# A change to a kernel

A Trainium2 kernel in raw Bass. Each change is traced through the code before it is run; then its result is given, and at the end why.

## The inputs

The reference program's inputs, by name, type and shape:

~~~text
L0_attn_hidden_states: float32 [8, 256, 256]
L0_attn_Wq: float32 [2048, 256]
L0_attn_Wk: float32 [2048, 256]
L0_attn_Wv: float32 [2048, 256]
L0_attn_Wg: float32 [2048, 256]
L0_attn_Wo: float32 [256, 2048]
L0_attn_Ws1: float32 [16, 256]
L0_attn_Ws2: float32 [1024, 16]
L0_attn_bs2: float32 [1024]
L0_attn_g_norm_weight: float32 [128]
L0_ffn_gate_W_packed: int32 [2048, 128]
L0_ffn_gate_scales: float32 [2048, 8]
L0_ffn_up_W_packed: int32 [2048, 128]
L0_ffn_up_scales: float32 [2048, 8]
L0_ffn_down_W_packed: int32 [256, 1024]
L0_ffn_down_scales: float32 [256, 64]
~~~

## The kernel

This version passes the check below. Parts that the changes do not touch are left out, as marked.

~~~python
from contextlib import ExitStack
import numpy as np
import concourse.bass as bass
from concourse import mybir
F32 = mybir.dt.float32
F32R = mybir.dt.float32r
F16 = mybir.dt.float16
I32 = mybir.dt.int32
ALU = mybir.AluOpType
ACT = mybir.ActivationFunctionType
AX_X = mybir.AxisListType.X
P = 128
B, T, D = 8, 256, 256
H, DK, DV, M = 16, 128, 128, 64
RANK = 16
MLP = 2048
HP = H // 2
BP = B // 2
TOK = 2 * T
KT = D // P
NT = TOK // P
NF = MLP // HP
EPS = 1e-5
CLAMP = 32.0
SCALE = DK ** -0.5
GELU_A, GELU_C = 0.044715, 0.7978845608028654
STEPS = HP * BP
GROUP = 32
SLOT_K = 3 * GROUP
WARM = 24
W_VG, W_QK, W_GU, W_OD = range(4)
def build(nc, x, w_qkvg, w_packed, w_scaled, w_slot, w_slot1, g_norm, rope_tab, out):
    with ExitStack() as ctx:
        def sb(name, shape, dt=F32):
            return ctx.enter_context(nc.sbuf_tensor(name, shape, dt))
        def sem(name):
            return ctx.enter_context(nc.semaphore(name))
# ... lines 38 to 57 left out
        ident = sb("ident", [P, P])
        esT = [sb(f"esT{i}", [P, TOK]) for i in range(2)]
        enzT = [sb(f"enzT{i}", [P, TOK]) for i in range(2)]
        esJ = sb("esJ", [P, NT, P])
# ... lines 62 to 66 left out
        G = [sb(f"G{i}", [P, NT * 256]) for i in range(2)]
# ... lines 68 to 95 left out
        bank = [ctx.enter_context(nc.psum_tensor(f"bank{i}", [P, 512], F32)) for i in range(8)]
        pj = bank[0:4]
        sc = bank[4:6]
        rg = bank[6:8]
        x_in = [sem(f"x_in{i}") for i in range(BP)]
# ... lines 101 to 112 left out
        ogT_hi, ff_sq, ff_tanh, inter_hi = sem("ogT_hi"), sem("ff_sq"), sem("ff_tanh"), sem("inter_hi")
        swapped, es_ready, J_ready, w_hi = sem("swapped"), sem("es_ready"), sem("J_ready"), sem("w_hi")
        xh_done, h1_done, ws1_hi = sem("xh_done"), sem("h1_done"), sem("ws1_hi")
        A_diag, W_diag, G_ready, okz_done, mx_done = (
            sem("A_diag"), sem("W_diag"), sem("G_ready"), sem("okz_done"), sem("mx_done"))
# ... lines 118 to 124 left out
        code_step = sem("code_step")
        ws2_lo, h1_lo = sem("ws2_lo"), sem("h1_lo")
        bn_done, mv_done, var_done, xn_done, xl_done = (
            sem("bn_done"), sem("mv_done"), sem("var_done"), sem("xn_done"), sem("xl_done"))
# ... lines 129 to 144 left out
        def wait(eng, s, value):
            if not isinstance(value, int) or value > 0:
                eng.wait_ge(s, value)
        def tokens(bp, tile=None):
            return slice(bp * TOK, (bp + 1) * TOK) if tile is None else slice(
                bp * TOK + tile * P, bp * TOK + (tile + 1) * P)
        def last_bank(h, part):
            return (sc, rg)[part][h]
        def each_stage(eng, stage):
            for hp in range(HP):
                for bp in range(BP):
                    stage(hp, bp, hp == bp == 0, hp == HP - 1 and bp == BP - 1)
        def three(pe, dst, stat, mov, start, stop):
            pe.matmul(dst, stat[0], mov[0], start=start, stop=False)
            pe.matmul(dst, stat[0], mov[1], start=False, stop=False)
            return pe.matmul(dst, stat[1], mov[0], start=False, stop=stop)
# ... lines 161 to 163 left out
            def load_x(bp):
                sp.dma_start(acc[:, bp * NT:(bp + 1) * NT, :],
                             x_rows[:, bp * NT:(bp + 1) * NT, :]).then_inc(x_in[bp], 16)
# ... lines 167 to 196 left out
        def _(pe):
            def project_vg(n, bp, hp, i, free):
                if i == 0:
                    wait(pe, w_lo, 4 * hp + W_VG + 1)
                if free:
                    pe.wait_ge(ff_gelu if i % 2 == 0 else inter_done, 2 * (n - 1) + i // 2 + 1)
                for k in range(KT):
                    mm = three(pe, pj[i][:, :], [a[:, k, tokens(bp, i)] for a in xhl],
                               [w[:, k, :] for w in wvg], k == 0, k == KT - 1)
                mm.then_inc(vg_full, 1)
            def project_qk(n, bp, hp, i):
# ... lines 208 to 213 left out
                mm.then_inc(qk_full, 1)
            def mlp_up(st, bp, hp, i):
                if i == 0:
                    wait(pe, w_lo, 4 * hp + W_GU + 1)
                pe.wait_ge(cos_done, 4 * st + i + 1)
                col = (i % 2 * 2 + i // 2) * P
                for k in range(KT):
                    mm = three(pe, pj[i][:, :], [w[:, k, col:col + P] for w in wgu],
                               [a[:, k, tokens(bp)] for a in xhl], k == 0, k == KT - 1)
                mm.then_inc(ffn_full, 1)
            def slot_scores(n, bp, hp):
                if bp == 0:
                    pe.wait_ge(ws2_lo, 4 * hp + 4)
                pe.matmul(sc[0][:, :] if n is not None else rg[0][:, :],
                          ws2[:, :], h1[:, bp, :], start=True, stop=True).then_inc(S_full, 1)
            def slot_transpose(dst, src):
                for i in range(NT):
                    mm = pe.transpose(dst[:, i * P:(i + 1) * P], src[:, i * P:(i + 1) * P], ident[:, :])
                mm.then_inc(E_full, 1)
            def scores(st, bp, i, hp):
                h, b = i // 2, i % 2
                if b == 0:
                    pe.wait_ge(roped, 4 * st + 2 * h + 2)
                dst = sc[b]
                t0 = b * T
                pe.matmul(dst[:, 0:T], qkT[:, 2 * h + 1, t0:t0 + P], qkT[:, 2 * h, t0:t0 + T],
                          start=True, stop=True)
                pe.matmul(dst[:, T:T + P], qkT[:, 2 * h + 1, t0 + P:t0 + T], qkT[:, 2 * h, t0 + P:t0 + T],
                          start=True, stop=True).then_inc(A_full, 1)
# ... lines 243 to 254 left out
            def slot_rows(st):
                pe.wait_ge(okz_done, st + 1)
                pe.wait_ge(state_off, st + 1)
                dst = sc[1]
                for i in range(NT):
                    mm = pe.transpose(dst[:, i * P:(i + 1) * P], okz[:, i * P:(i + 1) * P], ident[:, :])
                mm.then_inc(K_full, 1)
            def slot_weights(st, bp):
                for i in range(NT):
                    t = slice(i * P, (i + 1) * P)
                    for h in range(2):
                        g = slice(h * M, (h + 1) * M)
                        mm = pe.matmul(sc[h][:, t], esT[bp % 2][g, t], qe[g, t], start=True, stop=True)
                mm.then_inc(W_full, 1)
            def slot_states(st, bp):
                pe.wait_ge(v_ready, 4 * st + 4)
                for b in range(2):
                    for h in range(2):
                        m = slice(h * M, (h + 1) * M)
                        mm = pe.matmul(sc[1][m, b * DV:(b + 1) * DV], esJ[:, 2 * b, m],
                                       vS[bp % 2][:, 2 * b, h * DV:(h + 1) * DV], start=True, stop=True)
                mm.then_inc(state_full, 1)
# ... lines 277 to 292 left out
            def gated_transpose(done):
                for h in range(2):
                    pe.wait_ge(og_done, 2 * done - 1 + h)
                    for i in range(NT):
                        mm = pe.transpose(rg[h][:, i * P:(i + 1) * P],
                                          og[:, i * 256 + h * DV:i * 256 + (h + 1) * DV], ident[:, :])
                    mm.then_inc(ogT_full, 1)
            def outputs(done, b, hp, free_okz):
# ... lines 301 to 307 left out
                for tt in range(2):
                    cols = slice((2 * b + tt) * P, (2 * b + tt + 1) * P)
                    for s in range(4):
                        src = ogT if s < 2 else inter
                        mm = three(pe, rg[1 - b][:, tt * D:(tt + 1) * D],
                                   [src[u][s % 2][:, cols] for u in range(2)],
# ... lines 314 to 322 left out
            def last_outputs(i, units):
                cols = slice(i * P, (i + 1) * P)
                for s in units:
                    src = ogT if s < 2 else inter
                    if s < 2:
                        pe.wait_ge(last_hi, 2 * s + i // 2 + 1)
# ... lines 329 to 333 left out
            def transpose_x(bp, k, dst):
                if bp < 2:
                    pe.wait_ge(xn_done, bp + 1)
                else:
                    pe.wait_ge(xn_act, bp - 1)
                for i in range(NT):
                    mm = pe.transpose(dst[:, i * P:(i + 1) * P], xn[bp][:, i, k::KT], ident[:, :])
                mm.then_inc(xT_full, 1)
            def x_split(n):
                pe.wait_ge(xh_done, n)
                pe.wait_ge(xl_done, n)
            def slot_inner(bp, dst):
                x_split(KT * (bp + 1))
                for k in range(KT):
                    mm = three(pe, dst[:, :], [w[:, k, :] for w in ws1_s],
                               [a[:, k, tokens(bp)] for a in xhl], k == 0, k == KT - 1)
                mm.then_inc(h1_full, 1)
            pe.wait_ge(ident_set, 1)
            for i in range(WARM):
                pe.matmul(pj[3][:, 0:P], ident[:, :], ident[:, :], start=True, stop=True)
            for k in range(KT):
                transpose_x(0, k, rg[k])
            for i in range(NT):
                for k in range(KT):
                    if i == 0:
                        x_split(k + 1)
                        pe.wait_ge(w_lo if k else vg0_lo, 1)
                    mm = three(pe, pj[i][:, :], [a[:, k, tokens(0, i)] for a in xhl],
                               [w[:, k, :] for w in wvg], k == 0, k == KT - 1)
                mm.then_inc(vg_full, 1)
            pe.wait_ge(ws1_lo, 1)
            slot_inner(0, rg[0])
            project_qk(0, 0, 0, 0)
            project_qk(0, 0, 0, 1)
            transpose_x(1, 0, rg[1])
            transpose_x(1, 1, sc[0])
            project_qk(0, 0, 0, 2)
            project_qk(0, 0, 0, 3)
            pe.wait_ge(h1_done, 2)
            pe.wait_ge(h1_lo, 1)
            slot_scores(None, 0, 0)
            slot_inner(1, sc[1])
            def stage(hp, bp, first, last):
                st = 4 * hp + bp
                nbp = (bp + 1) % BP
                nhp = hp + 1 if bp == BP - 1 else hp
                php = hp - 1 if bp == 0 else hp
                prep = st + 2 if st < 2 else None
                if first:
                    mlp_up(st, bp, hp, 0)
                    mlp_up(st, bp, hp, 1)
                for i in (0, 1):
                    if first and i == 1:
                        pe.wait_ge(h1_done, 4)
                        pe.wait_ge(h1_lo, 2)
                    if not first:
                        pe.wait_ge(W_diag, 2 * st - 1 + i)
                    scores(st, bp, i, hp)
                if first:
                    mlp_up(st, bp, hp, 2)
                else:
                    mlp_up(st, bp, hp, 0)
                    mlp_up(st, bp, hp, 1)
                for i in (2, 3):
                    pe.wait_ge(A_off, 4 * st + i - 1)
                    scores(st, bp, i, hp)
                if not first:
                    mlp_up(st, bp, hp, 2)
                mlp_up(st, bp, hp, 3)
                if first:
                    pe.wait_ge(es_ready, 1)
                    slot_transpose(rg[0], esT[0])
                if not first:
                    gated_transpose(st)
                if not last:
                    pe.wait_ge(A_off, 4 * st + 3)
                    slot_scores(st, nbp, nhp)
                if not last:
                    project_vg(st + 1, nbp, nhp, 0, True)
                if not last:
                    project_vg(st + 1, nbp, nhp, 1, True)
                if not first:
                    pe.wait_ge(ogT_hi, 2 * st - 1)
                    pe.wait_ge(ogT_lo, 2 * st - 1)
                slot_reads(st)
                slot_states(st, bp)
                if not first:
                    outputs(st, 0, php, None)
                if not last:
                    project_vg(st + 1, nbp, nhp, 2, True)
                if prep:
                    pe.wait_ge(clip_done, st + 2)
                    transpose_x(prep, 0, sc[0])
                slot_rows(st)
                if prep:
                    x_split(KT * prep + 1)
                    transpose_x(prep, 1, sc[0])
                if not first:
                    outputs(st, 1, php, st + 1)
                if not last:
                    project_vg(st + 1, nbp, nhp, 3, True)
                pe.wait_ge(p_ready, st + 1)
                if not first:
                    pe.wait_ge(acc_done, 2 * st - 1)
                for i in range(NT):
                    mm = pe.transpose(rg[1][:, i * P:(i + 1) * P], sm[:, i * P:(i + 1) * P], ident[:, :])
                mm.then_inc(pT_full, 1)
                if not last:
                    project_qk(st + 1, nbp, nhp, 0)
                if prep:
                    slot_inner(prep, sc[0])
                if not last:
                    project_qk(st + 1, nbp, nhp, 1)
                if not last:
                    project_qk(st + 1, nbp, nhp, 2)
                pe.wait_ge(qe_ready, st + 1)
                if not last:
                    pe.wait_ge(es_ready, st + 2)
                    slot_transpose(rg[1], esT[nbp % 2])
                    pe.wait_ge(clip_done, st + 2)
                if prep:
                    pe.wait_ge(h1_done, 2 * prep + 2)
                    pe.wait_ge(h1_lo, prep + 1)
                slot_weights(st, bp)
                carried(st, last)
                if last:
                    pe.wait_ge(inter_done, 2 * STEPS)
                    pe.wait_ge(inter_lo, 2 * STEPS)
                    last_outputs(0, (2, 3))
                    last_outputs(1, (2, 3))
                if not last:
                    project_qk(st + 1, nbp, nhp, 3)
                values(st, bp, 0)
                values(st, bp, 1)
            each_stage(pe, stage)
# ... lines 469 to 475 left out
        def _(act):
            def split_hi(hp, which):
                if which == W_VG:
                    wait(act, vg_full, 16 * hp)
                    act.wait_ge(raw_in, 16 * hp + 16)
                    dst, src = wvg[0][:, :, :], raw_k[:, :, 512:1024]
                elif which == W_QK:
                    wait(act, qk_full, 16 * hp)
                    act.wait_ge(raw_in, 16 * hp + 16)
                    dst, src = wqk[0][:, :, :], raw_k[:, :, 0:512]
                elif which == W_GU:
                    wait(act, ffn_full, 16 * hp)
                    act.wait_ge(mlp_w, 2 * hp + 2)
                    dst, src = wgu[0][:, :, :], mlp_raw
                else:
                    wait(act, out_full, 8 * hp)
                    act.wait_ge(out_w, hp + 1)
                    act.wait_ge(down_w, 2 * hp + 2)
                    dst, src = wod[0][:, :, :].rearrange("p s c -> p (s c)"), od_raw
                act.activation(dst, src, ACT.Copy).then_inc(w_hi, 1)
            def prepare_scales(hp):
                act.wait_ge(scaled_in, 16 * hp + 16)
                act.activation(scaled[:, 0:512], scaled[:, 0:512], ACT.Copy, scale=2.0 ** 14)
                act.activation(scaled[:, 512:768], scaled[:, 512:768], ACT.Copy, scale=2.0 ** 13).then_inc(scales_set, 1)
            def prepare_out(hp):
                act.wait_ge(w_lo, 4 * hp + W_QK + 1)
                act.activation(od_raw[:, 0:512], scaled[:, 768:1280], ACT.Copy, scale=gn[:, 0:1]).then_inc(out_w, 1)
            def split_slot(hp):
                wait(act, S_full, BP * hp)
                act.wait_ge(ws2_in, 16 * hp + 16)
                act.activation(ws2[:, :], ws2_raw[:, :], ACT.Copy).then_inc(ws2_hi, 1)
            def copy_v(n, par, i):
                act.wait_ge(vg_full, 4 * n + i + 1)
                if i == 0:
                    wait(act, o_full, 2 * (n - 1))
                act.activation(vS[par][:, i, :], pj[i][:, 0:256], ACT.Copy).then_inc(v_ready, 1)
                wait(act, G_ready, 4 * n + i - 1)
                act.activation(th[i % 2][:, :], pj[i][:, 256:512], ACT.Tanh, scale=0.5).then_inc(gtanh, 1)
            def swap_halves(n, i):
                act.wait_ge(qk_full, 4 * n + i + 1)
                wait(act, roped, 4 * n + i - 1)
                act.activation(xs[i % 2][0:64, :], pj[i][64:128, :], ACT.Copy)
                act.activation(xs[i % 2][64:128, :], pj[i][0:64, :], ACT.Copy).then_inc(swapped, 1)
            def slot_exp(n, par):
                act.wait_ge(clip_done, n + 1)
                act.activation(esT[par][:, :], esT[par][:, :], ACT.Exp).then_inc(es_ready, 1)
            def copy_J(n, src):
                act.wait_ge(E_full, n + 1)
                wait(act, ok_full, n)
                act.activation(esJ[:, :, :].rearrange("p n m -> p (n m)"), src, ACT.Copy).then_inc(J_ready, 1)
            def softmax_exp(st):
                act.wait_ge(mx_done, st + 1)
                wait(act, pT_full, st)
                wait(act, rs_done, st)
                src = sc[1]
                for g in range(8):
                    c = slice(g * M, (g + 1) * M)
                    ins = act.activation(sm[:, c], src[:, c], ACT.Exp, bias=mx[:, g:g + 1], accum_out=ssum[:, g:g + 1])
                ins.then_inc(p_ready, 1)
            def off_diagonal(st, i):
                act.wait_ge(A_diag, 4 * st + i + 1)
                act.activation(At[i][:, 1, :], sc[i % 2][:, P:2 * P], ACT.Copy, scale=SCALE).then_inc(A_off, 1)
            def copy_state(st):
                act.wait_ge(state_full, st + 1)
                act.activation(state[:, :, :].rearrange("p b d -> p (b d)"), sc[1][:, 0:2 * DV],
                               ACT.Copy).then_inc(state_off, 1)
            def square_o(st, h):
# ... lines 543 to 548 left out
            def gated_hi(done, h):
                act.wait_ge(ogT_full, 2 * (done - 1) + h + 1)
                wait(act, out_full, 2 * (done - 1))
                act.activation(ogT[0][h][:, :], rg[h][:, :], ACT.Copy).then_inc(ogT_hi, 1)
            def gate_square(st, e):
                act.wait_ge(ffn_full, 4 * st + 2 * e + 1)
                wait(act, inter_done, 2 * (st - 1) + e + 1)
                act.activation(ffa[e][:, :], pj[2 * e][:, :], ACT.Square,
                               scale=GELU_A ** 0.5).then_inc(ff_sq, 1)
            def gate_tanh(st, e):
                act.wait_ge(ff_arg, 2 * st + e + 1)
                act.activation(ffb[e][:, :], ffb[e][:, :], ACT.Tanh, scale=GELU_C).then_inc(ff_tanh, 1)
            def hidden_hi(st, e):
                act.wait_ge(inter_done, 2 * st + e + 1)
                wait(act, out_full, 2 * st)
                act.activation(inter[0][e][:, :], ffb[e][:, :], ACT.Copy).then_inc(inter_hi, 1)
            def x_hi(bp, k, src):
                act.wait_ge(xT_full, KT * bp + k + 1)
                act.activation(xh[:, k, tokens(bp)], src[:, :], ACT.Copy).then_inc(xh_done, 1)
            def x_scale_act(bp):
                act.wait_ge(xnb_done, bp - 1)
                if bp == 3:
                    act.wait_ge(xT_full, KT * bp)
                for i in range(NT):
                    ins = act.activation(xn[bp][:, i, :], acc[:, bp * NT + i, :], ACT.Identity,
                                         bias=xnb[:, i:i + 1], scale=xrs[:, i:i + 1])
                ins.then_inc(xn_act, 1)
            def inner_copy(bp, src):
                act.wait_ge(h1_full, bp + 1)
                for g in range(2):
                    rows = slice(g * GROUP, g * GROUP + RANK)
                    act.activation(h1[rows, bp, :], src[rows, :], ACT.Copy).then_inc(h1_done, 1)
            act.wait_ge(raw0_in, 16)
            act.activation(wvg[0][:, 0, :], raw_k[:, 0, 512:1024], ACT.Copy).then_inc(vg0_hi, 1)
            act.activation(wvg[0][:, 1, :], raw_k[:, 1, 512:1024], ACT.Copy).then_inc(w_hi, 1)
            x_hi(0, 0, rg[0])
            x_hi(0, 1, rg[1])
            split_hi(0, W_QK)
            act.wait_ge(ws1_in, 16)
            for k in range(KT):
                ins = act.activation(ws1_s[0][:, k, :], ws1[:, k, :], ACT.Copy)
            ins.then_inc(ws1_hi, 1)
            copy_v(0, 0, 0)
            copy_v(0, 0, 1)
            prepare_scales(0)
            split_slot(0)
            copy_v(0, 0, 2)
            copy_v(0, 0, 3)
            act.wait_ge(const_set, 4)
            inner_copy(0, rg[0])
            swap_halves(0, 0)
            swap_halves(0, 1)
            split_hi(0, W_GU)
            x_hi(1, 0, rg[1])
            x_hi(1, 1, sc[0])
            swap_halves(0, 2)
            swap_halves(0, 3)
            inner_copy(1, sc[1])
            def stage(hp, bp, first, last):
                st = 4 * hp + bp
                npar = (bp + 1) % 2
                more = hp < HP - 1
                prep = st + 2 if st < 2 else None
                if first:
                    gate_square(st, 0)
                off_diagonal(st, 0)
                off_diagonal(st, 1)
                if not first:
                    gate_square(st, 0)
                gate_tanh(st, 0)
                if first:
                    slot_exp(0, 0)
                if bp == 1:
                    split_hi(hp, W_OD)
                if bp == 0 and not first:
                    prepare_out(hp)
                if bp == 2 and more:
                    prepare_scales(hp + 1)
                if bp == 3 and more:
                    split_hi(hp + 1, W_VG)
                off_diagonal(st, 2)
                if bp == 3 and more:
                    split_hi(hp + 1, W_QK)
                off_diagonal(st, 3)
                gate_square(st, 1)
                if first:
                    x_scale_act(prep)
                if not first:
                    gated_hi(st, 0)
                    gated_hi(st, 1)
                gate_tanh(st, 1)
                if first:
                    copy_J(0, rg[0][:, :])
                if not last:
                    slot_exp(st + 1, npar)
                    copy_v(st + 1, npar, 0)
                    copy_v(st + 1, npar, 1)
                copy_state(st)
                if bp == 3 and more:
                    split_hi(hp + 1, W_GU)
                if st == 1:
                    x_scale_act(prep)
                if first:
                    act.wait_ge(const_in, 32)
                    act.activation(gn[:, :], gn[:, :], ACT.Copy, scale=0.5).then_inc(gn_half, 1)
                    act.wait_ge(gn_half, 1)
                    prepare_out(0)
                if prep:
                    x_hi(prep, 0, sc[0])
                    x_hi(prep, 1, sc[0])
                if last:
                    hidden_hi(st, 0)
                    hidden_hi(st, 1)
                softmax_exp(st)
                if not last:
                    copy_v(st + 1, npar, 2)
                    copy_v(st + 1, npar, 3)
                    hidden_hi(st, 0)
                    hidden_hi(st, 1)
                if not last:
                    swap_halves(st + 1, 0)
                if prep:
                    inner_copy(prep, sc[0])
                if not last:
                    swap_halves(st + 1, 1)
                if bp == 2 and more:
                    split_slot(hp + 1)
                if not last:
                    copy_J(st + 1, rg[1][:, :])
                    swap_halves(st + 1, 2)
                    swap_halves(st + 1, 3)
                square_o(st, 0)
                square_o(st, 1)
            each_stage(act, stage)
            for h in range(2):
                for p in range(2):
                    act.wait_ge(ogT_full, 2 * (STEPS - 1) + 2 * h + p + 1)
                    act.activation(ogT[0][h][:, p * 256:(p + 1) * 256], last_bank(h, p)[:, 0:256],
                                   ACT.Copy).then_inc(last_hi, 1)
        @block.vector
        def _(dve):
            cos = rope[:, 0, :].unsqueeze(1).to_broadcast([P, 2, T])
            sin = rope[:, 1, :].unsqueeze(1).to_broadcast([P, 2, T])
            def two(ap):
                return ap.rearrange("p (b t) -> p b t", b=2)
            def score_diagonal(st, i):
                dve.wait_ge(A_full, 4 * st + i + 1)
                wait(dve, ok_full, st)
                src = sc[i % 2][:, 0:3 * P].rearrange("p (n t) -> p n t", n=3)
                dve.tensor_tensor(At[i][:, 0:3:2, :], src[:, 0:3:2, :], mask_a[:, :, :], ALU.mult).then_inc(A_diag, 1)
            def weight_diagonal(st, h):
                dve.wait_ge(W_full, st + 1)
                wait(dve, o_full, 2 * st)
                src = sc[h][:, :].rearrange("p (n t) -> p n t", n=NT)
                mask = mask_w[:, 0, :].unsqueeze(1).to_broadcast([P, NT, P])
                dve.tensor_tensor(Wt[h][:, :, :], src, mask, ALU.mult).then_inc(W_diag, 1)
            def norm_arg(done):
                dve.wait_ge(ms_done, 2 * done)
                dve.wait_ge(rs2_done, done)
                wait(dve, mse_done, done - 1)
                dve.tensor_tensor(msn[:, :], ms[:, :], rs2[:, :], ALU.mult).then_inc(msn_done, 1)
                dve.wait_ge(msn_done, done)
                wait(dve, pow_done, done - 1)
                dve.tensor_scalar(mse[:, :], msn[:, :], 1.0 / DV, EPS, ALU.mult, ALU.add).then_inc(mse_done, 1)
            def gate_scale(done):
                dve.wait_ge(pow_done, done)
                wait(dve, og_done, 2 * (done - 1))
                dve.tensor_tensor(scal[:, :], rstd[:, :], rs[:, :], ALU.mult).then_inc(scal_done, 1)
                dve.wait_ge(scal_done, done)
                wait(dve, ogT_full, 2 * (done - 1))
            def gate_o(par, h):
                for i in range(NT):
                    c = slice(i * 256 + h * DV, i * 256 + (h + 1) * DV)
                    ins = dve.scalar_tensor_tensor(
                        out=og[:, c], in0=rg[h][:, i * DV:(i + 1) * DV], scalar=scal[:, 2 * i + h:2 * i + h + 1],
                        in1=G[par][:, c], op0=ALU.mult, op1=ALU.mult)
                ins.then_inc(og_done, 1)
            def gated_lo(done, h):
                dve.wait_ge(ogT_hi, 2 * (done - 1) + h + 1)
                wait(dve, out_full, 2 * (done - 1))
                dve.tensor_tensor(ogT[1][h][:, :], rg[h][:, :], ogT[0][h][:, :].bitcast(F32),
                                  ALU.subtract).then_inc(ogT_lo, 1)
            def clip(n, par, src):
                dve.wait_ge(S_full, n + 1)
                wait(dve, W_full, n - 1)
                wait(dve, scan_done, 2 * (n - 1))
                dve.tensor_scalar(esT[par][:, :], src, CLAMP, -CLAMP, ALU.min, ALU.max).then_inc(clip_done, 1)
            def gate_g(n, par, i):
                dve.wait_ge(gtanh, 4 * n + i + 1)
                if i == 0:
                    wait(dve, og_done, 2 * (n - 1))
                dve.scalar_tensor_tensor(out=G[par][:, i * 256:(i + 1) * 256], in0=th[i % 2][:, :], scalar=1.0,
                                         in1=pj[i][:, 256:512], op0=ALU.add, op1=ALU.mult).then_inc(G_ready, 1)
            def cumulate(n, par):
                dve.wait_ge(es_ready, n + 1)
                wait(dve, qe_ready, n - 1)
                for b in range(2):
                    c = slice(b * T, (b + 1) * T)
                    dve.tensor_tensor_scan(enzT[par][:, c], esT[par][:, c], esT[par][:, c], 0.0,
                                           ALU.add, ALU.max).then_inc(scan_done, 1)
            def invert(n, par, b):
                dve.wait_ge(scan_done, 2 * n + b + 1)
                c = slice(b * T, (b + 1) * T)
                dve.reciprocal(enzT[par][:, c], enzT[par][:, c]).then_inc(enz_ready, 1)
            def softmax_in(st, par):
                dve.wait_ge(ok_full, st + 1)
                dve.wait_ge(enz_ready, 2 * st + 2)
                wait(dve, K_full, st)
                dve.tensor_tensor(okz[:, :], rg[0][:, :], enzT[par][:, :], ALU.mult).then_inc(okz_done, 1)
            def softmax_max(st):
                dve.wait_ge(K_full, st + 1)
                wait(dve, p_ready, st)
                dve.tensor_reduce(mx[:, :], sc[1][:, :].rearrange("p (g m) -> p g m", m=M),
                                  AX_X, ALU.max, negate=True).then_inc(mx_done, 1)
            def softmax_inverse(st):
# ... lines 764 to 769 left out
            def add_share(done, bp, b):
                dve.wait_ge(out_full, 2 * (done - 1) + b + 1)
                wait(dve, acc_done, 2 * (done - 1) + b)
                a = acc[:, bp * NT + 2 * b:bp * NT + 2 * b + 2, :].rearrange("p n c -> p (n c)")
                dve.tensor_tensor(a, rg[1 - b][:, :], a, ALU.add).then_inc(acc_done, 1)
            def gate_arg(st, e):
                dve.wait_ge(ff_sq, 2 * st + e + 1)
                wait(dve, inter_lo, 2 * (st - 1) + e + 1)
                dve.scalar_tensor_tensor(out=ffb[e][:, :], in0=ffa[e][:, :], scalar=1.0, in1=pj[2 * e][:, :],
                                         op0=ALU.add, op1=ALU.mult).then_inc(ff_arg, 1)
            def gate_gelu(st, e):
                dve.wait_ge(ff_tanh, 2 * st + e + 1)
                dve.scalar_tensor_tensor(out=ffa[e][:, :], in0=ffb[e][:, :], scalar=1.0, in1=pj[2 * e][:, :],
                                         op0=ALU.add, op1=ALU.mult).then_inc(ff_gelu, 1)
            def hidden(st, e):
                dve.wait_ge(ff_gelu, 2 * st + e + 1)
                dve.wait_ge(ffn_full, 4 * st + 2 * e + 2)
                dve.tensor_tensor(ffb[e][:, :], pj[2 * e + 1][:, :], ffa[e][:, :], ALU.mult).then_inc(inter_done, 1)
            def slot_query(st, par):
                dve.wait_ge(pT_full, st + 1)
                wait(dve, o_full, 2 * st)
                dve.tensor_tensor(qe[:, :], rg[1][:, :], enzT[par][:, :], ALU.mult).then_inc(qe_ready, 1)
            def rope_cos(n, i):
                dve.wait_ge(swapped, 4 * n + i + 1)
                wait(dve, roped, 4 * n + i - 1)
                dve.tensor_tensor(two(ra[i % 2][:, :]), two(pj[i][:, :]), cos, ALU.mult).then_inc(cos_done, 1)
            def rope_sin(n, i):
                dve.tensor_tensor(two(xs[i % 2][:, :]), two(xs[i % 2][:, :]), sin, ALU.mult).then_inc(sin_done, 1)
            def decode(hp, part):
                if part == 0:
                    dve.wait_ge(packed_in, 16 * hp + 16)
                    ins = dve.tensor_scalar(packed[:, :], packed[:, :], 0xFF, None, ALU.bitwise_and)
                else:
                    dve.wait_ge(code_step, 5 * hp + part)
                if part == 1:
                    ins = dve.scalar_tensor_tensor(out=codes[:, :], in0=packed[:, :], scalar=12, in1=packed[:, :],
                                                   op0=ALU.logical_shift_left, op1=ALU.bitwise_or)
                if part == 2:
                    ins = dve.tensor_scalar(packed[:, :], codes[:, :], 9, 0x0E000E00, ALU.logical_shift_left,
                                            ALU.bitwise_and)
                if part == 3:
                    ins = dve.tensor_scalar(codes[:, :], codes[:, :], 12, -0x7FFF8000, ALU.logical_shift_left,
                                            ALU.bitwise_and)
                if part == 4:
                    ins = dve.tensor_tensor(packed[:, :], packed[:, :], codes[:, :], ALU.bitwise_or)
                ins.then_inc(code_step, 1)
            def x_stats(bp):
                dve.wait_ge(x_in[bp], 16)
                wait(dve, mv_done, NT * bp)
                wait(dve, xn_done, min(bp, 2))
                wait(dve, xnb_done, bp - 2)
                for i in range(NT):
                    dve.bn_stats(bns[:, i, :], acc[:, bp * NT + i, :]).then_inc(bn_done, 1)
                for i in range(NT):
                    dve.wait_ge(bn_done, bp * NT + i + 1)
                    if i == 0 and bp:
                        dve.wait_ge(xpow_done, bp)
                    dve.bn_aggr(mv[:, i, :], bns[:, i, :]).then_inc(mv_done, 1)
                dve.wait_ge(mv_done, (bp + 1) * NT)
                dve.tensor_scalar(xvar[:, :], mv[:, :, 1], EPS, None, ALU.add).then_inc(var_done, 1)
            def x_scale(bp):
# ... lines 831 to 834 left out
                ins.then_inc(xn_done, 1)
            def x_bias(bp):
                dve.wait_ge(xpow_done, bp + 1)
                wait(dve, xn_act, bp - 2)
                dve.scalar_tensor_tensor(out=xnb[:, :], in0=mv[:, :, 0], scalar=-1.0, in1=xrs[:, :],
                                         op0=ALU.mult, op1=ALU.mult).then_inc(xnb_done, 1)
            def x_lo(bp, k, src):
                dve.wait_ge(xh_done, KT * bp + k + 1)
                dve.tensor_tensor(xl[:, k, tokens(bp)], src[:, :], xh[:, k, tokens(bp)].bitcast(F32),
                                  ALU.subtract).then_inc(xl_done, 1)
            def slot_lo(hp):
                rows = slice(GROUP, 2 * GROUP)
                dve.wait_ge(ws2_hi, hp + 1)
                dve.tensor_tensor(ws2[rows, :], ws2_raw[rows, :], ws2[rows, :].bitcast(F32),
                                   ALU.subtract).then_inc(ws2_lo, 4)
            def inner_lo(bp, src):
                dve.wait_ge(h1_done, 2 * bp + 2)
                dve.tensor_tensor(h1[2 * GROUP:2 * GROUP + RANK, bp, :], src[0:RANK, :],
                                  h1[0:RANK, bp, :].bitcast(F32), ALU.subtract).then_inc(h1_lo, 1)
            x_stats(0)
            x_scale(0)
            x_lo(0, 0, rg[0])
            x_lo(0, 1, rg[1])
            x_stats(1)
            decode(0, 0)
            decode(0, 1)
            x_scale(1)
            gate_g(0, 0, 0)
            gate_g(0, 0, 1)
            decode(0, 2)
            decode(0, 3)
            decode(0, 4)
            gate_g(0, 0, 2)
            gate_g(0, 0, 3)
            slot_lo(0)
            dve.wait_ge(const_in, 32)
            dve.wait_ge(consts, 1)
            inner_lo(0, rg[0])
            rope_cos(0, 0)
            rope_sin(0, 0)
            rope_cos(0, 1)
            rope_sin(0, 1)
            x_lo(1, 0, rg[1])
            x_lo(1, 1, sc[0])
            rope_cos(0, 2)
            rope_sin(0, 2)
            rope_cos(0, 3)
            rope_sin(0, 3)
            inner_lo(1, sc[1])
            x_stats(2)
            def stage(hp, bp, first, last):
                st = 4 * hp + bp
                par, npar, pbp = bp % 2, (bp + 1) % 2, (bp - 1) % BP
                more = hp < HP - 1
                if bp == 3 and more:
                    slot_lo(hp + 1)
                prep = st + 2 if st < 2 else None
                score_diagonal(st, 0)
                score_diagonal(st, 1)
                if first:
                    clip(0, 0, rg[0][:, :])
                    x_bias(prep)
                else:
                    norm_arg(st)
                gate_arg(st, 0)
                if first:
                    gate_gelu(st, 0)
                else:
                    gate_scale(st)
                    gate_o(npar, 0)
                score_diagonal(st, 2)
                if not first:
                    gate_o(npar, 1)
                    gate_gelu(st, 0)
                score_diagonal(st, 3)
                hidden(st, 0)
                if first:
                    cumulate(0, 0)
                gate_arg(st, 1)
                if st == 1:
                    x_stats(prep)
                if not first:
                    gated_lo(st, 0)
                if not last:
                    clip(st + 1, npar, sc[0][:, :])
                if not first:
                    gated_lo(st, 1)
                gate_gelu(st, 1)
                hidden(st, 1)
                if st == 1:
                    x_bias(prep)
                if not last:
                    gate_g(st + 1, npar, 0)
                    if first:
                        invert(0, 0, 0)
                    else:
                        cumulate(st + 1, npar)
                    gate_g(st + 1, npar, 1)
                if first:
                    invert(0, 0, 1)
                softmax_in(st, par)
                if first:
                    cumulate(1, 1)
                if prep:
                    x_lo(prep, 0, sc[0])
                if not last and not prep:
                    invert(st + 1, npar, 0)
                if bp == 2 and more:
                    decode(hp + 1, 2)
                    decode(hp + 1, 3)
                softmax_max(st)
                if prep:
                    x_lo(prep, 1, sc[0])
                    invert(st + 1, npar, 0)
                if not first:
                    add_share(st, pbp, 0)
                if bp == 1 and more:
                    decode(hp + 1, 0)
                    decode(hp + 1, 1)
                if bp == 2 and more:
                    decode(hp + 1, 4)
                if not last:
                    invert(st + 1, npar, 1)
                    gate_g(st + 1, npar, 2)
                softmax_inverse(st)
                if not first:
                    add_share(st, pbp, 1)
                if not last:
                    gate_g(st + 1, npar, 3)
                slot_query(st, par)
                if not last:
                    rope_cos(st + 1, 0)
                    rope_sin(st + 1, 0)
                if prep:
                    inner_lo(prep, sc[0])
                if not last:
                    rope_cos(st + 1, 1)
                    rope_sin(st + 1, 1)
                weight_diagonal(st, 0)
                weight_diagonal(st, 1)
                if not last:
                    rope_cos(st + 1, 2)
                    rope_sin(st + 1, 2)
                    rope_cos(st + 1, 3)
                    rope_sin(st + 1, 3)
# ... lines 980 to 1015 left out
        def _(pool):
            def split_lo(hp, which):
                pool.wait_ge(w_hi, 4 * hp + which + 1)
                if which == W_VG:
                    dst, src, hi = wvg[1][:, :, :], raw_k[:, :, 512:1024], wvg[0][:, :, :]
                elif which == W_QK:
                    dst, src, hi = wqk[1][:, :, :], raw_k[:, :, 0:512], wqk[0][:, :, :]
                elif which == W_GU:
                    dst, src, hi = wgu[1][:, :, :], mlp_raw, wgu[0][:, :, :]
                else:
                    dst, src, hi = (wod[1][:, :, :].rearrange("p s c -> p (s c)"), od_raw,
                                    wod[0][:, :, :].rearrange("p s c -> p (s c)"))
                pool.tensor_tensor(dst, src, hi.bitcast(F32), ALU.subtract).then_inc(w_lo, 1)
            def dequantise(hp, which):
                halves = packed[:, :].bitcast(F16).rearrange("p (n two) -> p n two", two=2)
                pool.wait_ge(code_step, 5 * hp + 5)
                pool.wait_ge(scales_set, hp + 1)
                if which == W_GU:
                    pool.wait_ge(w_lo, 4 * hp + W_QK + 1)
                    for k in range(KT):
                        pool.tensor_tensor(mlp_raw[:, k, :], halves[:, 0:512, k], scaled[:, 0:512],
                                           ALU.mult).then_inc(mlp_w, 1)
                else:
                    for e in range(2):
                        pool.tensor_tensor(od_raw[:, 512 + e * D:512 + (e + 1) * D], halves[:, 512:768, e],
                                           scaled[:, 512:768], ALU.mult).then_inc(down_w, 1)
            def rotate(n, i):
                pool.wait_ge(cos_done, 4 * n + i + 1)
                pool.wait_ge(sin_done, 4 * n + i + 1)
                wait(pool, A_full, 4 * n)
                pool.tensor_tensor(qkT[:, i, :], ra[i % 2][:, :], xs[i % 2][:, :], ALU.add).then_inc(roped, 1)
            def norm_pow(done):
                pool.wait_ge(mse_done, done)
                wait(pool, scal_done, done - 1)
                pool.tensor_tensor(rstd[:, :], mse[:, :], mhalf[:, :], ALU.pow).then_inc(pow_done, 1)
            def hidden_lo(st, e):
                pool.wait_ge(inter_hi, 2 * st + e + 1)
                pool.tensor_tensor(inter[1][e][:, :], ffb[e][:, :], inter[0][e][:, :].bitcast(F32),
                                   ALU.subtract).then_inc(inter_lo, 1)
            pool.memset(ident[:, :], 0.0).then_inc(const_set, 1)
            pool.memset(mhalf[:, :], -0.5)
            pool.memset(mask_a[:, :, :], SCALE).then_inc(const_set, 1)
            pool.memset(mask_w[:, :, :], 1.0)
            pool.wait_ge(const_set, 1)
            pool.affine_select(out=ident[:, :], in_=ident[:, :], compare_op=ALU.not_equal, fill=1.0, base=0,
                               pattern=[[-1, P]], channel_multiplier=1).then_inc(ident_set, 1)
            pool.memset(h1[0:2 * GROUP, :, :].bitcast(F32), 1.0).then_inc(const_set, 1)
            pool.wait_ge(const_set, 3)
            pool.memset(h1[2 * GROUP:, :, :].bitcast(F32), 0.0).then_inc(const_set, 1)
            pool.wait_ge(const_set, 4)
            for m in (mask_a, mask_w):
                ins = pool.affine_select(out=m[:, :, :], in_=m[:, :, :], compare_op=ALU.is_ge, fill=0.0, base=0,
                                         pattern=[[0, 2], [1, P]], channel_multiplier=-1)
            ins.then_inc(consts, 1)
            def x_pow(bp):
                pool.wait_ge(var_done, bp + 1)
                wait(pool, xn_done, min(bp, 2))
                wait(pool, xn_act, bp - 2)
                pool.tensor_tensor(xrs[:, :], xvar[:, :], mhalf[:, 0:NT], ALU.pow).then_inc(xpow_done, 1)
            x_pow(0)
            pool.wait_ge(xn_done, 1)
            for k in range(KT):
                pool.wait_ge(w_hi if k else vg0_hi, 1)
                pool.tensor_tensor(wvg[1][:, k, :], raw_k[:, k, 512:1024], wvg[0][:, k, :].bitcast(F32),
                                   ALU.subtract).then_inc(w_lo if k else vg0_lo, 1)
            split_lo(0, W_QK)
            x_pow(1)
            pool.wait_ge(ws1_hi, 1)
            pool.tensor_tensor(ws1_s[1][:, :, :], ws1, ws1_s[0][:, :, :].bitcast(F32), ALU.subtract).then_inc(ws1_lo, 1)
            dequantise(0, W_GU)
            rotate(0, 0)
            split_lo(0, W_GU)
            for i in range(1, 4):
                rotate(0, i)
            x_pow(2)
            def stage(hp, bp, first, last):
                st = 4 * hp + bp
                more = hp < HP - 1
                if not first:
                    norm_pow(st)
                if bp == 1:
                    dequantise(hp, W_OD)
                    split_lo(hp, W_OD)
                if st == 1:
                    x_pow(3)
                if bp == 3 and more:
                    split_lo(hp + 1, W_VG)
                    split_lo(hp + 1, W_QK)
                if bp == 3 and more:
                    dequantise(hp + 1, W_GU)
                    split_lo(hp + 1, W_GU)
                hidden_lo(st, 0)
                hidden_lo(st, 1)
                if not last:
                    for i in range(4):
                        rotate(st + 1, i)
            each_stage(pool, stage)
            for h in range(2):
                c = slice(h, 8, 2)
                pool.wait_ge(mse_done, STEPS + h)
                if h == 0:
                    pool.wait_ge(scal_done, STEPS - 1)
                pool.tensor_tensor(rstd[:, c], mse[:, c], mhalf[:, c], ALU.pow).then_inc(pow_done, 1)
def lay_out(a):
    c = np.ascontiguousarray
    def heads(w):
        return w.reshape(HP, 2, P, P, KT).transpose(0, 3, 4, 1, 2)
# ... lines 1123 to 1126 left out
    def units(w):
        return w.reshape(HP, P, 2, w.shape[1]).transpose(0, 3, 2, 1).reshape(HP, w.shape[1], 2 * P)
# ... lines 1129 to 1143 left out
def rope_table():
    pos = np.arange(T, dtype=np.float32)
    inv = (1.0 / np.power(np.float32(10000.0), np.arange(0, DK, 2, dtype=np.float32) / np.float32(DK))).astype(np.float32)
    ang = inv[:, None] * pos[None, :]
    cos, sin = np.cos(ang).astype(np.float32), np.sin(ang).astype(np.float32)
    return np.ascontiguousarray(np.stack([np.concatenate([cos, cos]), np.concatenate([-sin, sin])], axis=1))
def kernel(**inputs):
# ... lines 1151 to 1155 left out
    args = [nc.dram_tensor(f"in_{n}", a.shape, mybir.dt.from_np(a.dtype), kind="ExternalInput").ap()
            for n, a in arrays.items()]
    out = nc.dram_tensor("out_0", (B, T, D), F32, kind="ExternalOutput").ap()
# ... lines 1159 to 1162 left out
~~~

## The check

Each version is built for the chip and then run in the instruction-level simulator with its race detector on. The run must end, and the outputs must be finite and agree with the reference within bounds. A version can fail by a data race, a semaphore race, a deadlock, NaN or inf, wrong values, a read of memory that it has not written, or a refusal by the build. The simulator fills memory that was never written with NaN and refuses most reads of bytes that still belong to an earlier tile. The race detector takes semaphore waits and drains, with what follows from them, as order. Queue order serves between TensorE's matmuls and transposes, except in the row-tile case below; on another engine it does not order a compute instruction's write after an earlier compute instruction's read, whatever the distance. It also counts as data races, when nothing orders them, two engines on one PSUM bank and 32-partition quadrant, reads included; two matmuls from different row tiles of one tiling mode into one bank and quadrant; and two Pool instructions in which different Q7 cores both read or both write the same 16 partitions, the cores being counted from each operand's start partition. A wait on an engine's compute instruction covers its earlier compute instructions. Most reads of SBUF or PSUM bytes last written under another tensor's name are refused, padding included.

## Change 1, to the kernel above

~~~diff
--- before.py
+++ after.py
@@ -372,7 +372,7 @@
             pe.wait_ge(h1_done, 2)
             pe.wait_ge(h1_lo, 1)
             slot_scores(None, 0, 0)
-            slot_inner(1, sc[1])
+            slot_inner(1, rg[1])
             def stage(hp, bp, first, last):
                 st = 4 * hp + bp
                 nbp = (bp + 1) % BP
@@ -382,15 +382,17 @@
                 if first:
                     mlp_up(st, bp, hp, 0)
                     mlp_up(st, bp, hp, 1)
+                    pe.wait_ge(es_ready, 1)
+                    slot_transpose(rg[0], esT[0])
                 for i in (0, 1):
-                    if first and i == 1:
-                        pe.wait_ge(h1_done, 4)
-                        pe.wait_ge(h1_lo, 2)
                     if not first:
                         pe.wait_ge(W_diag, 2 * st - 1 + i)
                     scores(st, bp, i, hp)
                 if first:
                     mlp_up(st, bp, hp, 2)
+                    mlp_up(st, bp, hp, 3)
+                    pe.wait_ge(h1_done, 4)
+                    pe.wait_ge(h1_lo, 2)
                 else:
                     mlp_up(st, bp, hp, 0)
                     mlp_up(st, bp, hp, 1)
@@ -399,10 +401,7 @@
                     scores(st, bp, i, hp)
                 if not first:
                     mlp_up(st, bp, hp, 2)
-                mlp_up(st, bp, hp, 3)
-                if first:
-                    pe.wait_ge(es_ready, 1)
-                    slot_transpose(rg[0], esT[0])
+                    mlp_up(st, bp, hp, 3)
                 if not first:
                     gated_transpose(st)
                 if not last:
@@ -424,8 +423,10 @@
                 if prep:
                     pe.wait_ge(clip_done, st + 2)
                     transpose_x(prep, 0, sc[0])
+                if first:
+                    transpose_x(prep, 1, rg[1])
                 slot_rows(st)
-                if prep:
+                if st == 1:
                     x_split(KT * prep + 1)
                     transpose_x(prep, 1, sc[0])
                 if not first:
@@ -433,7 +434,9 @@
                 if not last:
                     project_vg(st + 1, nbp, nhp, 3, True)
                 pe.wait_ge(p_ready, st + 1)
-                if not first:
+                if first:
+                    x_split(KT * (prep + 1))
+                else:
                     pe.wait_ge(acc_done, 2 * st - 1)
                 for i in range(NT):
                     mm = pe.transpose(rg[1][:, i * P:(i + 1) * P], sm[:, i * P:(i + 1) * P], ident[:, :])
@@ -598,12 +601,13 @@
             inner_copy(0, rg[0])
             swap_halves(0, 0)
             swap_halves(0, 1)
-            split_hi(0, W_GU)
             x_hi(1, 0, rg[1])
             x_hi(1, 1, sc[0])
+            split_hi(0, W_GU)
+            slot_exp(0, 0)
             swap_halves(0, 2)
             swap_halves(0, 3)
-            inner_copy(1, sc[1])
+            inner_copy(1, rg[1])
             def stage(hp, bp, first, last):
                 st = 4 * hp + bp
                 npar = (bp + 1) % 2
@@ -611,13 +615,12 @@
                 prep = st + 2 if st < 2 else None
                 if first:
                     gate_square(st, 0)
+                    copy_J(0, rg[0][:, :])
                 off_diagonal(st, 0)
                 off_diagonal(st, 1)
                 if not first:
                     gate_square(st, 0)
                 gate_tanh(st, 0)
-                if first:
-                    slot_exp(0, 0)
                 if bp == 1:
                     split_hi(hp, W_OD)
                 if bp == 0 and not first:
@@ -637,8 +640,6 @@
                     gated_hi(st, 0)
                     gated_hi(st, 1)
                 gate_tanh(st, 1)
-                if first:
-                    copy_J(0, rg[0][:, :])
                 if not last:
                     slot_exp(st + 1, npar)
                     copy_v(st + 1, npar, 0)
@@ -655,7 +656,7 @@
                     prepare_out(0)
                 if prep:
                     x_hi(prep, 0, sc[0])
-                    x_hi(prep, 1, sc[0])
+                    x_hi(prep, 1, rg[1] if first else sc[0])
                 if last:
                     hidden_hi(st, 0)
                     hidden_hi(st, 1)
@@ -872,16 +873,17 @@
             inner_lo(0, rg[0])
             rope_cos(0, 0)
             rope_sin(0, 0)
+            x_lo(1, 0, rg[1])
+            x_lo(1, 1, sc[0])
             rope_cos(0, 1)
             rope_sin(0, 1)
-            x_lo(1, 0, rg[1])
-            x_lo(1, 1, sc[0])
+            clip(0, 0, rg[0][:, :])
             rope_cos(0, 2)
             rope_sin(0, 2)
+            cumulate(0, 0)
             rope_cos(0, 3)
             rope_sin(0, 3)
-            inner_lo(1, sc[1])
-            x_stats(2)
+            inner_lo(1, rg[1])
             def stage(hp, bp, first, last):
                 st = 4 * hp + bp
                 par, npar, pbp = bp % 2, (bp + 1) % 2, (bp - 1) % BP
@@ -892,25 +894,25 @@
                 score_diagonal(st, 0)
                 score_diagonal(st, 1)
                 if first:
-                    clip(0, 0, rg[0][:, :])
-                    x_bias(prep)
+                    gate_arg(st, 0)
+                    x_stats(2)
+                    gate_gelu(st, 0)
+                    score_diagonal(st, 2)
+                    score_diagonal(st, 3)
+                    hidden(st, 0)
+                    invert(0, 0, 0)
+                    gate_arg(st, 1)
                 else:
                     norm_arg(st)
-                gate_arg(st, 0)
-                if first:
-                    gate_gelu(st, 0)
-                else:
+                    gate_arg(st, 0)
                     gate_scale(st)
                     gate_o(npar, 0)
-                score_diagonal(st, 2)
-                if not first:
+                    score_diagonal(st, 2)
                     gate_o(npar, 1)
                     gate_gelu(st, 0)
-                score_diagonal(st, 3)
-                hidden(st, 0)
-                if first:
-                    cumulate(0, 0)
-                gate_arg(st, 1)
+                    score_diagonal(st, 3)
+                    hidden(st, 0)
+                    gate_arg(st, 1)
                 if st == 1:
                     x_stats(prep)
                 if not first:
@@ -921,17 +923,15 @@
                     gated_lo(st, 1)
                 gate_gelu(st, 1)
                 hidden(st, 1)
-                if st == 1:
+                if prep:
                     x_bias(prep)
                 if not last:
                     gate_g(st + 1, npar, 0)
                     if first:
-                        invert(0, 0, 0)
+                        invert(0, 0, 1)
                     else:
                         cumulate(st + 1, npar)
                     gate_g(st + 1, npar, 1)
-                if first:
-                    invert(0, 0, 1)
                 softmax_in(st, par)
                 if first:
                     cumulate(1, 1)
@@ -944,7 +944,7 @@
                     decode(hp + 1, 3)
                 softmax_max(st)
                 if prep:
-                    x_lo(prep, 1, sc[0])
+                    x_lo(prep, 1, rg[1] if first else sc[0])
                     invert(st + 1, npar, 0)
                 if not first:
                     add_share(st, pbp, 0)
@@ -1083,9 +1083,8 @@
             pool.wait_ge(ws1_hi, 1)
             pool.tensor_tensor(ws1_s[1][:, :, :], ws1, ws1_s[0][:, :, :].bitcast(F32), ALU.subtract).then_inc(ws1_lo, 1)
             dequantise(0, W_GU)
-            rotate(0, 0)
             split_lo(0, W_GU)
-            for i in range(1, 4):
+            for i in range(4):
                 rotate(0, i)
             x_pow(2)
             def stage(hp, bp, first, last):
~~~

### Trace

1. The diff, hunk by hunk.
- PE prologue: `slot_inner(1, ...)` targets rg[1] instead of sc[1].
- PE stage, first: `es_ready` wait and `slot_transpose(rg[0], esT[0])` move ahead of scores 0 and 1. The h1_done 4 / h1_lo 2 waits move behind `mlp_up(...,3)`, which now precedes scores 2 and 3.
- PE stage, non-first: `mlp_up(...,3)` keeps its place.
- PE prep in stage 0: `transpose_x(2, 1, rg[1])` goes before `slot_rows`. Stage 1 keeps sc[0]. `x_split(KT * (prep + 1))` = 6 is added before the pT transposes.
- ACT prologue: x_hi(1,·) before `split_hi(0, W_GU)`, `slot_exp(0, 0)` added, `inner_copy(1, rg[1])`.
- ACT stage 0: `copy_J` after `gate_square(st, 0)`, old slot_exp and copy_J removed, `x_hi(prep, 1, rg[1])`.
- DVE prologue: x_lo(1,·) before rope 1, clip and cumulate of 0 moved in, `inner_lo(1, rg[1])`, `x_stats(2)` removed.
- DVE stage 0: new order with `x_stats(2)` inside, `invert(0,0,0)` earlier, and `x_bias(prep)` only after `hidden(st, 1)`. x_lo(2,1) reads rg[1].
- Pool: `rotate(0, 0)` goes after `split_lo(0, W_GU)`.

2. rg[1] in the prologue. It holds transposed x(1,0). Is it still being read when slot_inner(1) overwrites it? `slot_inner` begins with `x_split(KT * (bp + 1))`, that is xh_done 4 and xl_done 4, which covers ACT's x_hi(1,0), x_hi(1,1) and DVE's x_lo of both. Readers of the new contents: `inner_copy` waits h1_full 2, and `inner_lo` waits h1_done 4, so ACT and DVE do not read the bank together. Ordered.

3. rg[0] in the prologue. `slot_scores(None,0,0)` writes it after h1_done 2 and h1_lo 1. clip waits S_full 1, slot_exp waits clip_done 1, and the PE waits es_ready 1 before the transpose overwrites rg[0]. `copy_J` waits E_full 1. esT[0] is then read by PE and by cumulate (es_ready 1), and these two reads in SBUF, one by PE and one by DVE, do no harm.

4. Can the prologue queues block each other?
- ACT: after swap 1, x_hi(1,0) needs xT_full 3, which PE supplies after project_qk 0 and 1. split_hi(W_GU) needs mlp_w 2; Pool gives it in `dequantise(0, W_GU)`, needing w_lo 2, scales_set 1 and code_step 5, all from earlier work.
- ACT slot_exp(0,0) needs clip_done 1. DVE's clip sits after rope_cos(0,1), which needs swapped 2, already given. PE's S_full 1 comes after project_qk 3. The waits in project_qk are left out; its printed position is unchanged.
- ACT swap 2 needs roped 1: Pool rotate(0,0) needs cos_done 1, sin_done 1 and follows split_lo, which needs w_hi 3. The w_hi increments are k=1, W_QK, W_GU, so 3 is reached before slot_exp.
- DVE rope 2 needs swapped 3 and roped 1; cumulate needs es_ready 1; rope 3 needs swapped 4 and roped 2. All come from behind instructions that can proceed.
The prologue runs through.

5. sc[0] and sc[1] at scores. sc[0] held x(1,1), whose readers are covered by PE's x_split(4). sc[1] has no earlier user in the new prologue, so the removed h1 waits left nothing open there. The moved waits still precede `slot_scores(0, 1, 0)`, which reads h1[:,1,:].

6. PE stage 0 first trips. mlp_up 0 and 1 need cos_done 1 and 2, then es_ready 1, then scores 0 and 1 need roped 2, mlp_up 2 and 3 need cos_done 3 and 4, scores 2 needs A_off 1 and scores 3 needs A_off 2. ffn_full reaches 4. None needs later DVE work than score_diagonal 0 and 1.

7. ACT and DVE in stage 0, by hand. ACT: gate_square(0,0), copy_J(0), off_diagonal 0 and 1 (A_diag 2), gate_tanh(0,0) (ff_arg 1), off_diagonal 2 and 3, gate_square(0,1) (ffn_full 3). DVE: score_diagonal 0 and 1, gate_arg(0,0), x_stats(2), gate_gelu(0,0) (ff_tanh 1), score_diagonal 2 and 3, hidden(0,0) (ff_gelu 1, ffn_full 2), invert(0,0,0) (scan_done 1), gate_arg(0,1) (ff_sq 2). These pair off. Pool's x_pow(2) waits var_done 3 from x_stats(2), now in the stage; it is behind the four rotates only, so it gives xpow_done 3.

8. Next on ACT comes the unchanged `if first: x_scale_act(prep)`, with prep = 2. Its first line is `act.wait_ge(xnb_done, bp - 1)`, which is xnb_done >= 1. Who gives that? Only `x_bias` carries `.then_inc(xnb_done, 1)` in the printed code. The removed lines had x_bias(2) near the head of DVE's stage 0. Now its first call is the one after `hidden(st, 1)`.

9. Does DVE reach it? After gate_arg(0,1) DVE runs clip(1,1,sc[0]), which needs S_full 2: PE reaches slot_scores after A_off 3, already given. Then `gate_gelu(st, 1)` has `dve.wait_ge(ff_tanh, 2 * st + e + 1)` = ff_tanh >= 2. ff_tanh is incremented only in `gate_tanh`: the first by gate_tanh(0,0), the second by gate_tanh(0,1). On ACT, gate_tanh(0,1) is after `x_scale_act(prep)`. So ACT waits for xnb_done 1 before issuing gate_tanh(0,1), while DVE waits for ff_tanh 2 before issuing x_bias(2). ACT's queue is strict FIFO in the Trainium skill's page "TensorE: Matmul & The Clock Gate", as is DVE's, so neither can pass its wait. The cycle is closed.

10. Could a hidden line raise xnb_done? x_scale is partly left out, but its printed end increments xn_done, and the counting fits x_bias alone: x_scale_act(3) waits 2, x_stats(3) waits 1. In stage 1 the same call follows copy_state and gate_tanh, so the late x_bias would be safe there; only stage 0 has ACT's call ahead of gate_tanh(st, 1).

11. The remaining places, briefly. transpose_x(2,1,rg[1]) comes after slot_inner(1)'s readers (h1_done 4, h1_lo 2 waited by PE), and the pT transposes into rg[1] follow x_split(6). They lie after the block, since transpose_x(2,·) needs xn_act 1. No earlier data race appears in the prologue or in stage 0 up to the block.

12. Weighing: the two-queue cycle x_scale_act(2) -> x_bias(2) -> gate_gelu(0,1) -> gate_tanh(0,1) -> x_scale_act(2) occurs on every schedule in stage 0. No race was found ahead of it. The forecast is a deadlock.

Verdict before the run: it deadlocks (chance of passing: 2 in 100).

### Result

The version deadlocked.

~~~text
DeadlockException: Deadlock detected!
simulate(): machine quiescent with 32 timeline(s) still parked — deadlock:
  core 0 I-10787: parked on SemWait { wait: SyncWait { sync_type: semaphore, id: 138, ant_name: Some("ff_tanh"), wait_mode: sem_ge_imm, wait_value: Some(2), wait_reg: None }, receive_overhead_ns: 7 }
  core 0 I-14699: parked on SemWait { wait: SyncWait { sync_type: semaphore, id: 139, ant_name: Some("inter_hi"), wait_mode: sem_ge_imm, wait_value: Some(1), wait_reg: None }, receive_overhead_ns: 35 }
  core 0 I-325: parked on SemWait { wait: SyncWait { sync_type: semaphore, id: 163, ant_name: Some("ff_gelu"), wait_mode: sem_ge_imm, wait_value: Some(2), wait_reg: None }, receive_overhead_ns: 29 }
[cut]
~~~

## Trying a fix

Steps 8 and 9 found it. The message's `ff_tanh` 2 is DVE's `gate_gelu(0, 1)`; `ff_gelu` 2 is PE's `project_vg(1, 1, 0, 2, True)`, and `inter_hi` 1 Pool's `hidden_lo(0, 0)`. The rest is cut. `x_bias(2)` must precede `gate_gelu(0, 1)`. Moving `copy_J` also likely uncovered `slot_states`; wait for `A_off`.

~~~diff
--- before.py
+++ after.py
@@ -416,4 +416,5 @@
                     pe.wait_ge(ogT_lo, 2 * st - 1)
                 slot_reads(st)
+                pe.wait_ge(A_off, 4 * st + 4)
                 slot_states(st, bp)
                 if not first:
@@ -902,4 +903,5 @@
                     hidden(st, 0)
                     invert(0, 0, 0)
+                    x_bias(prep)
                     gate_arg(st, 1)
                 else:
@@ -924,5 +926,5 @@
                 gate_gelu(st, 1)
                 hidden(st, 1)
-                if prep:
+                if st == 1:
                     x_bias(prep)
                 if not last:
~~~

`x_bias(2)` now needs only `xpow_done` 3, which Pool gives after `x_stats(2)`, so `xnb_done` 1 frees `x_scale_act(2)` and then `gate_tanh(0, 1)`. Stage 1 keeps its call. `A_off` 4 comes from ACT before `x_scale_act(2)`, so the added wait closes no cycle; it orders the read of `sc[1]` before `slot_states`. The remaining risk is a race in later use of `rg[1]` or in left-out lines; it looks small. Chance of passing: 87 in 100.

The patched version passed the check.

The run confirms that the moved `x_bias(2)` opens the cycle and that nothing it hid fails, though the version was not run on a chip. The `A_off` wait rests on a guess at left-out lines and was not tested alone; the failing run already had PE past `slot_states` with no race reported. From stage 1 on, `ogT_hi` gives that order already. The statement above that `x_bias(2)` must precede `gate_gelu(0, 1)` is too strict: by the printed code, moving `x_scale_act(2)` behind `gate_tanh(0, 1)` would open the same cycle with `x_bias(2)` left where the change put it. That version was not run.

## Why change 1 failed

An engine stopped at a wait issues nothing behind it, so a producer has to stand ahead of every wait that depends on its own consumer. The order of issue comes from the code and from the Trainium skill's page "TensorE: Matmul & The Clock Gate", which makes the ScalarE and VectorE queues strict FIFO. Before the change, `x_bias(prep)` stood right after `clip(0, 0, ...)`, ahead of both `gate_gelu` calls. A chip would hang as well (not run there).

The trace in hindsight. The forecast was right, and steps 8 and 9 decided it. The message confirms the DVE half of step 9, and the run getting that far supports step 4, which left open the waits inside `project_qk`. Step 10 set aside the left-out lines of `x_scale` by the printed `xn_done` increment and the counts; the result agrees. Step 11 looked only briefly at later accesses, which the failing run did not all reach; the patched version ran through them and passed.

To carry over. When a producer is moved later on one engine's queue, list its consumers on the other engines, and check that no wait now ahead of the producer needs, directly or through further engines, an increment that a consumer's queue issues only after its own wait.
